# A change to a kernel

A Trainium2 kernel in Tile for eight cores. Each change is traced through the code before it is run; then its result is given, and at the end why.

## The inputs

From the reference program:

~~~python
kernel_name = 'mk_conv_preact_d2_conv_nhwc64_r2_232b6f'
~~~

The reference program's inputs, by name, type and shape, before any split over the cores:

~~~text
x: bfloat16 [8, 128, 128, 32]
L0_conv_w15: bfloat16 [5, 5, 96, 32]
L0_conv_b15: bfloat16 [32]
L0_conv_w25: bfloat16 [5, 5, 32, 32]
L0_conv_b25: bfloat16 [32]
L0_conv_w13: bfloat16 [3, 3, 96, 32]
L0_conv_b13: bfloat16 [32]
L0_conv_w23: bfloat16 [3, 3, 32, 32]
L0_conv_b23: bfloat16 [32]
L0_conv_w12: bfloat16 [2, 2, 96, 32]
L0_conv_b12: bfloat16 [32]
L0_conv_w22: bfloat16 [2, 2, 32, 32]
L0_conv_b22: bfloat16 [32]
L0_conv_wd1: bfloat16 [3, 3, 32, 32]
L0_conv_bd1: bfloat16 [32]
L0_conv_wd2: bfloat16 [3, 3, 32, 32]
L0_conv_bd2: bfloat16 [32]
L0_conv_wd3: bfloat16 [3, 3, 32, 32]
L0_conv_bd3: bfloat16 [32]
L0_conv_wca: bfloat16 [1, 1, 32, 96]
L0_conv_bca: bfloat16 [96]
L0_conv_wcb: bfloat16 [3, 3, 128, 32]
L0_conv_bcb: bfloat16 [32]
L0_conv_bn_gamma: bfloat16 [32]
L0_conv_bn_beta: bfloat16 [32]
L0_conv_bn_mean: bfloat16 [32]
L0_conv_bn_var: bfloat16 [32]
L0_conv_whf: bfloat16 [1, 1, 96, 32]
L0_conv_bhf: bfloat16 [32]
L1_conv_codebook: bfloat16 [512, 32]
~~~

## The kernel

This version passes the check below.

~~~python
import numpy as np
import concourse.bass as bass
import concourse.tile as tile
from concourse import mybir
from concourse.libnrt import (
    TRN2_NUM_CORES_PER_NODE as NODE,
    PhysicalAddress,
    get_dma_mask_from_physical,
    logical_to_physical_core_id,
)
AF = mybir.ActivationFunctionType
ALU = mybir.AluOpType
AX = mybir.AxisListType
F32 = mybir.dt.float32
F16 = mybir.dt.float16
BF16 = mybir.dt.bfloat16
I32 = mybir.dt.int32
U32 = mybir.dt.uint32
U16 = mybir.dt.uint16
def input_shard_spec():
    return {"x": (("core_a", "core_b", "hbm"), None, None, None)}
def _route(logical, parity):
    me = logical_to_physical_core_id(logical, parity, trn_type="TRN2")
    root = logical_to_physical_core_id(logical - logical % 8, parity, trn_type="TRN2")
    return me, root, get_dma_mask_from_physical(me, root)
LAYOUT16 = {}
LAYOUT32 = {}
def _consts():
    p = np.arange(128)
    c = p % 32
    b = p // 32
    eye32 = (c[:, None] == c[None, :]).astype(np.float32)
    parts16 = []
    def add16(name, a):
        a = np.asarray(a, np.float32).reshape(128, -1)
        off = sum(q.shape[1] for q in parts16)
        LAYOUT16[name] = (off, a.shape[1])
        parts16.append(a)
    vl = np.zeros((128, 64))
    vh = np.zeros((128, 64))
    for h2 in range(64):
        vl[2 * h2, h2] = vl[2 * h2 + 1, h2] = 0.5
        vh[2 * h2, h2], vh[2 * h2 + 1, h2] = -0.5, 0.5
    add16("VL", vl)
    add16("VH", vh)
    add16("ID", np.eye(128))
    sgn = np.array([[1, -1, -1, 1], [1, -1, 1, -1], [1, 1, -1, -1], [1, 1, 1, 1]], np.float32)
    m1 = np.zeros((128, 128))
    for pb in range(4):
        for pos in range(4):
            for ch in range(32):
                m1[32 * pb + ch, 32 * pos + ch] = 0.5 * sgn[pos, pb]
    add16("M1", m1)
    m3 = np.zeros((128, 4, 128))
    for g in range(4):
        for pos in range(4):
            for ch in range(32):
                m3[32 * g + ch, g, 32 * pos + ch] = 0.5
    add16("M3", m3)
    sel = np.zeros((128, 2, 64))
    for pos in range(4):
        i, j = pos // 2, pos % 2
        for ch in range(32):
            sel[32 * pos + ch, i, 32 * j + ch] = 1
    add16("SEL", sel)
    ca = np.zeros((128, 128))
    ca[p % 32 == 0] = 1
    ca[p % 32 == 1] = 4096
    add16("CA", ca)
    add16("CB", np.full((128, 128), 128.0))
    add16("CC", np.full((128, 128), 1.0 / 32.0))
    add16("RB", np.full((128, 512), -3072.0))
    add16("RC", np.tile(np.where(np.arange(512) < 256, np.arange(512) / 512.0, 0.5), (128, 1)))
    k16 = np.concatenate(parts16, 1).astype(np.float16)
    parts32 = []
    def add32(name, a):
        a = np.asarray(a, np.float32).reshape(128, -1)
        off = sum(q.shape[1] for q in parts32)
        LAYOUT32[name] = (off, a.shape[1])
        parts32.append(a)
    add32("A", 0.25 * eye32)
    add32("B", 0.5 * eye32 * (b[:, None] == 0))
    add32("ONES", np.ones((128, 128)))
    add32("NHALF", np.full((128, 128), -0.5))
    add32("eps3", np.full((128, 1), 1e-3))
    add32("pm5", np.full((128, 1), -0.5))
    add32("pp5", np.full((128, 1), 0.5))
    add32("nm2", np.where(b == 0, -2.0, 0.0))
    add32("mhl", np.where(b >= 2, 1.0, 0.0))
    add32("slh", np.where(b < 2, -0.5, 0.5))
    add32("mh", np.where(c == 0, 1.0, 0.0))
    add32("mB", np.where(c == 1, 3072.0, 0.0))
    k32 = np.concatenate(parts32, 1).astype(np.float32)
    return k16, k32
def kernel(tc, ins, outs):
    nc = tc.nc
    PSUM = bass.MemoryType.PSUM
    k16, k32 = _consts()
    d16 = nc.inline_tensor(k16)
    d32 = nc.inline_tensor(k32)
    V, S, G, T = nc.vector, nc.scalar, nc.gpsimd, nc.tensor
    I = {k.replace("L0_conv_", "").replace("L1_conv_", ""): v for k, v in ins.items()}
    mm = T.matmul
    pools = []
    def pool(name, **kw):
        cm = tc.tile_pool(name=name, **kw)
        p = cm.__enter__()
        pools.append(cm)
        return p
    sp = pool("sb", bufs=1)
    dp = pool("db", bufs=2)
    def sb(name, shape, dt):
        return sp.tile(shape, dt, name=name)
    xs = sp.tile([128, 4096], BF16, tag="big0", name="xs")
    xv = I["x"][0].rearrange("h w c -> h (w c)")
    c16 = sb("c16", list(k16.shape), F16)
    c32 = sb("c32", list(k32.shape), F32)
    def K16(n):
        o, l = LAYOUT16[n]
        return c16[:, o:o + l]
    def K32(n):
        o, l = LAYOUT32[n]
        return c32[:, o:o + l]
    TB = {5: 0, 3: 25, 2: 34}
    w1r = sb("w1r", [128, 38, 32], BF16)
    vec = sb("vec", [16, 128], BF16)
    w2 = sb("w2", [128, 38, 32], BF16)
    wd = sb("wd", [128, 27, 32], BF16)
    wca = sb("wca", [128, 128], BF16)
    wcb = sb("wcb", [128, 9, 32], BF16)
    whf = sb("whf", [128, 32], BF16)
    cbn = sb("cbn", [128, 4, 32], BF16)
    V.memset(vec[:], 40.0)
    V.memset(w1r[0:32], 0.0)
    V.memset(wca[:, 0:32], 0.0)
    V.memset(whf[0:32], 0.0)
    nc.sync.dma_start(xs[:, 0:1024], xv[:, 0:1024])
    nc.scalar.dma_start(c16[:, :256], d16[:, :256])
    nc.scalar.dma_start(xs[:, 1024:2048], xv[:, 1024:2048])
    nc.sync.dma_start(xs[:, 2048:3072], xv[:, 2048:3072])
    nc.scalar.dma_start(xs[:, 3072:4096], xv[:, 3072:4096])
    nc.sync.dma_start(c32[:], d32[:])
    for k in (2, 3, 5):
        nc.sync.dma_start(w1r[32:128, TB[k]:TB[k] + k * k, :], I["w1%d" % k].rearrange("a b i o -> i (a b) o"))
    nc.sync.dma_start(cbn[:], I["codebook"].rearrange("(k p) c -> p k c", p=128))
    names = ["b15", "b13", "b12", "b25", "b23", "b22", "bd1", "bd2", "bd3", "bcb", "bn_gamma", "bn_beta", "bn_mean", "bn_var", "bhf"]
    for r, n in enumerate(names):
        (nc.sync, G)[r % 2].dma_start(vec[r:r + 1, :].rearrange("p (q c) -> p q c", q=4), I[n][:].unsqueeze(0).broadcast_to([4, 32]).unsqueeze(0))
    G.dma_start(vec[15:16, 32:128], I["bca"][:].unsqueeze(0))
    for k in (2, 3, 5):
        for q in range(4):
            nc.sync.dma_start(w2[32 * q:32 * q + 32, TB[k]:TB[k] + k * k, :], I["w2%d" % k].rearrange("a b i o -> i (a b) o"))
    nc.sync.dma_start(c16[:, 256:], d16[:, 256:])
    nc.sync.dma_start(whf[32:128], I["whf"][0, 0])
    for l in range(3):
        for q in range(4):
            nc.sync.dma_start(wd[32 * q:32 * q + 32, 9 * l:9 * l + 9, :], I["wd%d" % (l + 1)].rearrange("a b i o -> i (a b) o"))
    for q in range(4):
        nc.sync.dma_start(wca[32 * q:32 * q + 32, 32:128], I["wca"][0, 0])
    nc.sync.dma_start(wcb[:], I["wcb"].rearrange("a b i o -> i (a b) o"))
    evs = [sb("ev%d" % w, [128, 8, 512], BF16) for w in range(7)]
    for e in evs:
        nc.sync.dma_start(e[:].rearrange("p r f -> p (r f)"), xv)
    def border(eng, t, p):
        R, C = t.shape[-2], t.shape[-1]
        eng.memset(t[:, 0:p, :], 0.0)
        eng.memset(t[:, R - p:R, :], 0.0)
        eng.memset(t[:, p:R - p, 0:p], 0.0)
        eng.memset(t[:, p:R - p, C - p:C], 0.0)
    H = sb("H", [128, 68, 68], F16)
    border(V, H, 2)
    Y = {k: sb("Y%d" % k, [128, 20, 68], F16) for k in (5, 3, 2)}
    for k in (2, 3, 5):
        border(V if k < 5 else G, Y[k], 2)
    Dg = sb("Dg", [128, 20, 68], F16)
    border(G, Dg, 2)
    Ds = [sb("Ds%d" % i, [128, 2, 12, 68], F16) for i in range(3)]
    for t in Ds:
        G.memset(t[:, :, 0:2], 0.0)
        G.memset(t[:, :, 10:12], 0.0)
        G.memset(t[:, :, 2:10, 0:2], 0.0)
        G.memset(t[:, :, 2:10, 66:68], 0.0)
    P = sb("P", [128, 66, 66], F16)
    border(G, P, 1)
    def powr(out, a, e):
        G.tensor_tensor(out, a, K32("pm5" if e < 0 else "pp5"), op=ALU.pow)
    lh = sp.tile([128, 64, 2, 32], F16, tag="big1", name="lh")
    xp = xs[:].rearrange("h (w j c) -> h w j c", j=2, c=32)
    for q in range(4):
        sl = slice(16 * q, 16 * q + 16)
        V.tensor_tensor(lh[:, sl, 0, :], xp[:, sl, 0, :], xp[:, sl, 1, :], op=ALU.add)
        V.tensor_tensor(lh[:, sl, 1, :], xp[:, sl, 1, :], xp[:, sl, 0, :], op=ALU.subtract)
    st = sb("st", [128, 8, 6], F32)
    vt = sb("vt", [128, 16], F32)
    with tc.tile_pool(name="ps1", bufs=1, space=PSUM) as pp:
        for q in range(8):
            ps = pp.tile([128, 512], F32, tag="dw", bufs=5, name="dw")
            for w in range(8):
                w2i = 8 * q + w
                for bd in range(4):
                    mm(ps[32 * bd:32 * bd + 32, 64 * w:64 * w + 64], lh[:, w2i, bd // 2, :], K16("VH" if bd % 2 else "VL"),
                       start=(w == 0), stop=(w == 7), skip_group_check=True)
            S.activation(H[:, 2:66, 2 + 8 * q:10 + 8 * q].rearrange("p h w -> p w h"), ps[:].rearrange("p (w h) -> p w h", w=8), AF.Identity)
            V.bn_stats(st[:, q, :], ps[:])
        mv = sb("mv", [128, 2], F32)
        V.bn_aggr(mv[:], st[:])
        ex = sb("ex", [128, 1], F32)
        V.scalar_tensor_tensor(ex[:], mv[:, 0:1], mv[:, 0:1], mv[:, 1:2], op0=ALU.mult, op1=ALU.add)
        pst = pp.tile([128, 2], F32, tag="sm", bufs=2, name="pst")
        mm(pst[:, 0:1], K32("A"), ex[:], start=True, stop=True, skip_group_check=True)
        mm(pst[:, 1:2], K32("B"), mv[:, 0:1], start=True, stop=True, skip_group_check=True)
        sm = sb("sm", [128, 2], F32)
        V.tensor_copy(sm[:], pst[:])
        vv = sb("vv", [128, 1], F32)
        V.scalar_tensor_tensor(vv[:], sm[:, 1:2], sm[:, 1:2], sm[:, 0:1], op0=ALU.mult, op1=ALU.subtract)
        V.tensor_scalar(vv[:], vv[:], -1.0, 1e-5, op0=ALU.mult, op1=ALU.add)
        rs = sb("rs", [128, 1], F32)
        powr(rs[:], vv[:], -0.5)
        w1 = sb("w1", [128, 38, 32], F16)
        V.tensor_scalar(w1[:, 0:25], w1r[:, 0:25], rs[:], None, op0=ALU.mult)
        V.tensor_scalar(w1[:, 25:38], w1r[:, 25:38], rs[:], None, op0=ALU.mult)
    def lrelu(dst, u):
        V.scalar_tensor_tensor(dst, u, 0.3, u, op0=ALU.mult, op1=ALU.max)
    hs = sb("hs", [128, 1], F32)
    hfn = sp.tile([128, 64, 64], F16, tag="big2", name="hfn")
    dg = sb("dg", [128, 1], F32)
    M1s = sb("M1s", [128, 128], F16)
    M2 = sb("M2", [128, 4, 32], F16)
    bhp = sb("bhp", [128, 1], F32)
    bds = sb("bds", [128, 3], F32)
    sg = sb("sg", [128, 2], F32)
    vb = sb("vb", [128, 1], F32)
    def small():
        V.tensor_scalar(hs[:], sm[:, 1:2], K32("nm2"), rs[:], op0=ALU.mult, op1=ALU.mult)
        G.tensor_scalar(hfn[:], H[:, 2:66, 2:66], rs[:], hs[:], op0=ALU.mult, op1=ALU.add)
        V.tensor_scalar(dg[:], K32("mhl"), rs[:], 1.0, op0=ALU.mult, op1=ALU.add)
        V.tensor_scalar(M1s[:], K16("M1"), dg[:], None, op0=ALU.mult)
        for q in range(4):
            V.tensor_scalar(M2[:, q, :], whf[:], -0.5 if q < 2 else 0.5, None, op0=ALU.mult)
        V.tensor_scalar(bhp[:], vt[:, 14:15], K32("slh"), None, op0=ALU.mult)
        for l, e in enumerate((3, 5, 7)):
            V.tensor_scalar(bds[:, l:l + 1], vt[:, 6 + l:7 + l], 2.0 ** -e, None, op0=ALU.mult)
        V.tensor_tensor(vb[:], vt[:, 13:14], K32("eps3"), op=ALU.add)
        powr(vb[:], vb[:], -0.5)
        V.tensor_tensor(sg[:, 0:1], vb[:], vt[:, 10:11], op=ALU.mult)
        V.tensor_tensor(sg[:, 1:2], vt[:, 9:10], vt[:, 12:13], op=ALU.subtract)
        V.tensor_scalar(sg[:, 1:2], sg[:, 1:2], sg[:, 0:1], vt[:, 11:12], op0=ALU.mult, op1=ALU.add)
    cbT = sb("cbT", [128, 512], F32)
    cbq = sb("cbq", [128, 512], F32)
    tab = sb("tab", [128, 1536, 2], BF16)
    cmx = sb("cmx", [128, 2], F32)
    nq = sb("nq", [128, 512], F32)
    cbe = sb("cbe", [128, 4, 2, 8, 16], BF16)
    def codebook_a(pc):
        cbr = sb("cbr", [128, 4, 4, 32], BF16)
        for q in range(4):
            V.tensor_copy(cbr[:, :, q, :], cbn[:])
        for q in range(8):
            G.tensor_copy(cbe[:, :, :, q, :], cbn[:].rearrange("p k (q e) -> p k e q", e=2))
        for k in range(4):
            mm(pc[:, 128 * k:128 * k + 128], cbr[:, k].rearrange("p q c -> p (q c)"), K16("ID"), start=(k == 0), stop=(k == 3), skip_group_check=True)
        V.tensor_copy(cbT[:], pc[:])
        V.tensor_tensor(cbq[:], cbT[:], cbT[:], op=ALU.mult)
        V.tensor_tensor(cbT[:, 256:], cbT[:, 256:], cbT[:, :256], op=ALU.subtract)
        G.memset(tab[:, 0:512], 0.0)
        G.memset(tab[:, 1024:1536], 0.0)
    def codebook_b(ztile1):
        for e in range(2):
            pt = ztile1()
            for k in range(4):
                mm(pt[:, 128 * k:128 * k + 128], cbe[:, k, e].rearrange("p q c -> p (q c)"), K16("ID"), start=(k == 0), stop=(k == 3), skip_group_check=True)
            S.activation(tab[:, 512:1024, e], pt[:], AF.Identity)
        pn = ztile1()
        mm(pn[:], K32("NHALF")[0:32, :], cbq[0:32, :], start=True, stop=True)
        V.tensor_copy(nq[:], pn[:])
        V.tensor_reduce(cmx[:, 0:1], nq[:], axis=AX.X, op=ALU.min)
        V.tensor_scalar(cmx[:, 0:1], cmx[:, 0:1], -1.0, 1e-30, op0=ALU.mult, op1=ALU.add)
        V.tensor_scalar(cmx[:, 1:2], cmx[:, 0:1], 2.0, None, op0=ALU.mult)
        V.tensor_tensor(nq[:, 256:], nq[:, 256:], nq[:, :256], op=ALU.subtract)
    xf = sp.tile([128, 4, 64, 16], F16, tag="big0", name="xf")
    xg = sp.tile([128, 64, 64], F16, tag="big1", name="xg")
    st2 = sb("st2", [128, 8, 6], F32)
    am16 = sb("am16", [128, 512], F16)
    am = sb("am", [128, 3], F32)
    with tc.tile_pool(name="ps2", bufs=1, space=PSUM, reuse_waits="tile") as pp:
        def ztile1():
            return pp.tile([128, 512], F32, tag="z", bufs=8, name="z")
        def ztile():
            return [ztile1() for _ in range(4)]
        def halo_g(D, up=True):
            for g in range(4):
                if g > 0 and up:
                    V.tensor_copy(D[32 * g:32 * g + 32, 0:2, 2:66], D[32 * g - 32:32 * g, 16:18, 2:66])
                if g < 3:
                    G.tensor_copy(D[32 * g:32 * g + 32, 18:20, 2:66], D[32 * g + 32:32 * g + 64, 2:4, 2:66])
        def halo_s(D):
            def qd(c):
                return D[32 * c:32 * c + 32]
            for a in (0, 2):
                V.tensor_copy(qd(a + 1)[:, :, 0:2, 2:66], qd(a)[:, :, 8:10, 2:66])
                V.tensor_copy(qd(a)[:, :, 10:12, 2:66], qd(a + 1)[:, :, 2:4, 2:66])
                G.tensor_copy(qd(a)[:, 1, 0:2, 2:66], qd(a + 1)[:, 0, 8:10, 2:66])
                G.tensor_copy(qd(a + 1)[:, 0, 10:12, 2:66], qd(a)[:, 1, 2:4, 2:66])
            V.tensor_copy(qd(2)[:, 0, 0:2, 2:66], qd(1)[:, 1, 8:10, 2:66])
            V.tensor_copy(qd(1)[:, 1, 10:12, 2:66], qd(2)[:, 0, 2:4, 2:66])
        def evac(pz, bias, scale):
            us = [dp.tile([128, 512], F16, tag="u2%d" % b, name="u2") for b in range(2)]
            for p in range(2):
                q = slice(64 * p, 64 * p + 64)
                S.activation(us[0][q], pz[2 * p][q], AF.Identity, bias=bias[q], scale=scale)
                V.tensor_scalar(us[1][q], pz[2 * p + 1][q], scale, bias[q], op0=ALU.mult, op1=ALU.add)
            return us
        def conv1(k, bi, extra=None):
            ps = [ztile1(), ztile1()]
            o = {5: 2, 3: 1, 2: 0}[k]
            for h in range(2):
                for t in range(k * k):
                    dy, dx = t // k - o, t % k - o
                    for g in range(4):
                        r0 = 2 + 16 * g + 8 * h + dy
                        mm(ps[h][32 * g:32 * g + 32, :], w1[:, TB[k] + t, :], H[:, r0:r0 + 8, 2 + dx:66 + dx],
                           start=(t == 0), stop=(t == k * k - 1), skip_group_check=True)
            if extra:
                extra()
            for h in range(2):
                u = dp.tile([128, 512], F16, tag="u1", name="u1")
                S.activation(u[:], ps[h][:], AF.Identity, bias=vt[:, bi:bi + 1])
                lrelu(Y[k][:, 2 + 8 * h:10 + 8 * h, 2:66], u[:].rearrange("p (a b) -> p a b", a=8))
            halo_g(Y[k], up=k != 2)
        def pvec():
            pv = ztile1()[:, 0:16]
            mm(pv, vec[:], K16("ID")[0:16, 0:16], start=True, stop=True)
            V.tensor_copy(vt[:], pv)
            small()
        conv1(2, 2, pvec)
        conv1(3, 1)
        codebook_a(ztile1())
        conv1(5, 0)
        codebook_b(ztile1)
        def conv2(k):
            pz = ztile()
            o = {5: 2, 3: 1, 2: 0}[k]
            for t in range(k * k):
                dy, dx = t // k - o, t % k - o
                for h in range(2):
                    for g in range(4):
                        c = 2 * (g // 2) + h
                        r0 = 2 + 8 * h + dy
                        mm(pz[g][32 * c:32 * c + 32, :], w2[32 * g:32 * g + 32, TB[k] + t, :],
                           Y[k][32 * g:32 * g + 32, r0:r0 + 8, 2 + dx:66 + dx],
                           start=(t == 0), stop=(t == k * k - 1), skip_group_check=True)
            return evac(pz, vt[:, {5: 3, 3: 4, 2: 5}[k]:{5: 4, 3: 5, 2: 6}[k]], 1.0)
        def strips(D, s):
            return D[:, s, 2:10, 2:66]
        def r8(ap):
            return ap.rearrange("p (a b) -> p a b", a=8)
        u = conv2(2)
        v2 = sb("v2", [128, 2, 512], F16)
        for b in range(2):
            lrelu(v2[:, b], u[b][:])
        u = conv2(3)
        for b in range(2):
            v3 = dp.tile([128, 512], F16, tag="v3", name="v3")
            lrelu(v3[:], u[b][:])
            V.tensor_tensor(strips(Ds[0], b), r8(v3[:]), r8(v2[:, b]), op=ALU.add)
        halo_s(Ds[0])
        u = conv2(5)
        for b in range(2):
            lrelu(strips(Ds[1], b), r8(u[b][:]))
        halo_s(Ds[1])
        def tap(l, pz, D, strip, h, t, start, stop):
            dy, dx = 2 * (t // 3 - 1), 2 * (t % 3 - 1)
            for c in range(4):
                if strip:
                    g = 2 * (c // 2) + h
                    rhs = D[32 * c:32 * c + 32, h, 2 + dy:10 + dy, 2 + dx:66 + dx]
                else:
                    g = 2 * (c // 2) + h
                    rhs = D[32 * c:32 * c + 32, 2 + 8 * h + dy:10 + 8 * h + dy, 2 + dx:66 + dx]
                mm(pz[c][32 * g:32 * g + 32, :], wd[32 * c:32 * c + 32, 9 * l + t, :], rhs, start=start, stop=stop, skip_group_check=True)
        UP, MID, DN = (0, 1, 2), (3, 4, 5), (6, 7, 8)
        pz = ztile()
        for t in range(9):
            for h in range(2):
                tap(0, pz, Ds[0], True, h, t, t == 0, False)
        for h in range(2):
            for t in MID:
                tap(0, pz, Ds[1], True, h, t, False, False)
        for t in UP + DN:
            for h in range(2):
                tap(0, pz, Ds[1], True, h, t, False, t == 8)
        u = evac(pz, bds[:, 0:1], 2.0 ** -3)
        for b in range(2):
            lrelu(Dg[:, 2 + 8 * b:10 + 8 * b, 2:66], r8(u[b][:]))
        halo_g(Dg)
        pz = ztile()
        for t in MID:
            tap(1, pz, Dg, False, 0, t, t == 3, False)
        for a, b in ((MID, DN), (UP, UP), (DN, ())):
            for i in range(3):
                tap(1, pz, Dg, False, 1, a[i], a[i] == 3, a[i] == 8)
                if b:
                    tap(1, pz, Dg, False, 0, b[i], False, b[i] == 2)
        u = evac(pz, bds[:, 1:2], 2.0 ** -2)
        for b in range(2):
            lrelu(strips(Ds[2], b), r8(u[b][:]))
        halo_s(Ds[2])
        pz = ztile()
        for h in range(2):
            for t in MID:
                tap(2, pz, Ds[2], True, h, t, t == 3, False)
        for t in UP + DN:
            for h in range(2):
                tap(2, pz, Ds[2], True, h, t, False, t == 8)
        u = evac(pz, bds[:, 2:3], 2.0 ** -2)
        d3 = sb("d3", [128, 1024], F16)
        for b in range(2):
            lrelu(d3[:, 512 * b:512 * b + 512], u[b][:])
        S.preload_act_table(AF.Sigmoid)
        for h in range(2):
            pz = ztile()
            for g in range(4):
                mm(pz[g][:], wca[32 * g:32 * g + 32, :], d3[32 * g:32 * g + 32, 512 * h:512 * h + 512], start=True, stop=True)
            al = [dp.tile([128, 512], F16, tag="al%d" % g, name="al") for g in range(4)]
            for g in range(4):
                S.activation(al[g][:], pz[g][:], AF.Sigmoid, bias=vt[:, 15:16], scale=2.0 ** 7)
                r0 = 16 * g + 8 * h
                V.tensor_tensor(P[:, 1 + r0:9 + r0, 1:65], al[g][:].rearrange("p (a b) -> p a b", a=8), hfn[:, r0:r0 + 8, :], op=ALU.mult)
        S.preload_act_table(AF.Silu)
        m3 = K16("M3").rearrange("p (g n) -> p g n", g=4)
        pL = sb("pL", [128, 1024], F16)
        def x1_high(px, h):
            for g in range(4):
                r0 = 16 * g + 8 * h
                mm(px[g][:], M1s[:], H[:, 2 + r0:10 + r0, 2:66], start=True, stop=False)
                mm(px[g][:], M2[:].rearrange("p q c -> p (q c)"), P[:, 1 + r0:9 + r0, 1:65], start=False, stop=False)
        def x1_low(px, h):
            for g in range(4):
                r0 = 16 * g + 8 * h
                q = 4 * h + g
                ps = px[g][:]
                ch = xf[:, g, :, 8 * h:8 * h + 8]
                mm(ps, m3[:, g, :], pL[:, 512 * h:512 * h + 512], start=False, stop=True)
                S.activation(ch.rearrange("p w h -> p h w"), ps.rearrange("p (h w) -> p h w", h=8), AF.Identity, bias=bhp[:])
                V.bn_stats(st2[:, q, :], ps)
                if q in (2, 5):
                    V.tensor_reduce(am[:, q // 5:q // 5 + 1], ch, axis=AX.XY, op=ALU.max, apply_absolute_value=True)
                elif q == 0:
                    S.activation(am16[:], ps, AF.Abs, bias=bhp[:])
                else:
                    xa = dp.tile([128, 512], F16, tag="xa", name="xa")
                    S.activation(xa[:], ps, AF.Abs, bias=bhp[:])
                    V.tensor_tensor(am16[:], am16[:], xa[:], op=ALU.max)
                G.tensor_copy(xg[:, :, r0:r0 + 8], ch)
        def gated(h, ts):
            for t in ts:
                dy, dx = t // 3 - 1, t % 3 - 1
                for g in range(4):
                    r0 = 1 + 16 * g + 8 * h + dy
                    mm(pc[h][32 * g:32 * g + 32, :], wcb[:, t, :], P[:, r0:r0 + 8, 1 + dx:65 + dx],
                       start=(t == 3), stop=(t == 8), skip_group_check=True)
        def silu(h):
            S.activation(pL[:, 512 * h:512 * h + 512], pc[h][:], AF.Silu, bias=sg[:, 1:2], scale=sg[:, 0:1])
        px0 = ztile()
        x1_high(px0, 0)
        pc = [ztile1(), ztile1()]
        gated(0, MID + UP + DN)
        silu(0)
        gated(1, MID)
        x1_low(px0, 0)
        gated(1, UP + DN)
        silu(1)
        px1 = ztile()
        x1_high(px1, 1)
        x1_low(px1, 1)
    with tc.tile_pool(name="ps3", bufs=1, space=PSUM, reuse_waits="tile") as pp:
        mv2 = sb("mv2", [128, 3], F32)
        V.bn_aggr(mv2[:, 0:2], st2[:])
        V.tensor_tensor(mv2[:, 0:1], mv2[:, 0:1], bhp[:], op=ALU.add)
        V.scalar_tensor_tensor(mv2[:, 1:2], mv2[:, 0:1], mv2[:, 0:1], mv2[:, 1:2], op0=ALU.mult, op1=ALU.add)
        pst = pp.tile([128, 2, 512], F32, tag="sc", bufs=4, name="pst2")[:, 0, 0:2]
        mm(pst, K32("A"), mv2[:, 0:2], start=True, stop=True)
        V.tensor_reduce(am[:, 2:3], am16[:], axis=AX.X, op=ALU.max)
        s2 = sb("s2", [128, 2], F32)
        V.tensor_copy(s2[:], pst)
        v2 = sb("v2s", [128, 1], F32)
        V.scalar_tensor_tensor(v2[:], s2[:, 0:1], s2[:, 0:1], s2[:, 1:2], op0=ALU.mult, op1=ALU.subtract)
        V.tensor_scalar(v2[:], v2[:], -1.0, 1e-5, op0=ALU.mult, op1=ALU.add)
        rs2 = sb("rs2", [128, 1], F32)
        powr(rs2[:], v2[:], -0.5)
        nm = sb("nm", [128, 1], F32)
        V.tensor_scalar(nm[:], s2[:, 0:1], -1.0, None, op0=ALU.mult)
        V.tensor_reduce(mv2[:, 2:3], am[:], axis=AX.X, op=ALU.max)
        ab = sb("ab", [128, 2], F32)
        V.scalar_tensor_tensor(ab[:, 0:1], nm[:], s2[:, 0:1], mv2[:, 2:3], op0=ALU.max, op1=ALU.add)
        xcs = {}
        def centre(W, eng):
            xcs[W] = dp.tile([128, 4, 128], F16, tag="xc", name="xc")
            eng.tensor_scalar(xcs[W][:], xf[:, :, 8 * W:8 * W + 8, :].rearrange("p s w h -> p s (w h)"), s2[:, 0:1], None, op0=ALU.subtract)
        centre(0, V)
        centre(1, V)
        V.tensor_scalar(ab[:, 0:1], ab[:, 0:1], rs2[:], None, op0=ALU.mult)
        V.tensor_tensor(ab[:, 1:2], ab[:, 0:1], ab[:, 0:1], op=ALU.mult)
        pr = pp.tile([128, 2, 512], F32, tag="sc", bufs=4, name="pr")[:, 0, 0:1]
        mm(pr, K32("ONES"), ab[:, 1:2], start=True, stop=True)
        r2 = sb("r2", [128, 1], F32)
        V.tensor_scalar(r2[:], pr, cmx[:, 1:2], None, op0=ALU.mult)
        powr(r2[:], r2[:], 0.5)
        sc = sb("sc", [128, 1], F32)
        V.tensor_scalar(sc[:], r2[:], cmx[:, 0:1], 1.0 / 32000.0, op0=ALU.add, op1=ALU.mult)
        V.reciprocal(sc[:], sc[:])
        rc = sb("rc", [128, 1], F32)
        V.tensor_tensor(rc[:], rs2[:], sc[:], op=ALU.mult)
        cbs = sb("cbs", [128, 512], F16)
        S.activation(cbs[:], cbT[:], AF.Copy, scale=rc[:])
        mhs = sb("mhs", [128, 1], F32)
        V.tensor_tensor(mhs[:], K32("mh"), sc[:], op=ALU.mult)
        rA = sb("rA", [128, 512], F16)
        V.tensor_scalar(rA[:], nq[:], mhs[:], K32("mB"), op0=ALU.mult, op1=ALU.add)
        ident = K16("ID")
        sel = K16("SEL").rearrange("p (i n) -> p i n", i=2)
        ixs = [sb("ix%d" % i, [128, 17], U16) for i in range(2)]
        for t in ixs:
            V.memset(t[:], 512)
        evs.append(sp.tile([128, 8, 512], BF16, tag="big2", name="ev7"))
        nc.sync.dma_start(evs[7][:].rearrange("p r f -> p (r f)"), xv)
        obs = [sb("ob%d" % w, [128, 512], BF16) for w in range(8)]
        ov = outs[0].rearrange("r (h i) w c -> i h r (w c)", i=2)
        gts = {}
        tasks = [(W, s4, i) for W in range(8) for s4 in range(4) for i in range(2)]
        slot, keys = {}, {}
        def steps(n, step):
            W, s4, i = tasks[n]
            for j in range(2):
                q = 64 * i + 32 * j
                out = slot[n][:, j, :]
                if step == 0:
                    mm(out, xcs[W][q:q + 32, s4, :], cbs[q:q + 32, :], start=True, stop=False)
                elif step == 1:
                    mm(out, K16("CA")[q:q + 32, :], rA[q:q + 32, :], start=False, stop=False)
                elif step == 2:
                    mm(out, K16("CB")[q:q + 32, :], K16("RB")[q:q + 32, :], start=False, stop=False)
                else:
                    mm(out, K16("CC")[q:q + 32, :], K16("RC")[q:q + 32, :], start=False, stop=True)
        def fold(n):
            W, s4, i = tasks[n]
            rl = dp.tile([128, 2, 256], F32, tag="rl", bufs=3, name="rl")
            S.activation(rl[:], slot[n][:, :, 256:512], AF.Relu)
            for j in range(2):
                kc = 8 * j + 4 * i + s4
                V.tensor_tensor_reduce(dp.tile([128, 256], BF16, tag="junk", bufs=6, name="junk")[:], slot[n][:, j, 0:256], rl[:, j], 1.0, -1e9, ALU.add, ALU.max, keys[W][:, kc:kc + 1])
        def gather(W, key):
            ki = dp.tile([128, 16], I32, tag="ki", name="ki")
            V.tensor_scalar(ki[:], key[:], 512.0, None, op0=ALU.mult)
            ix = ixs[W % 2]
            V.tensor_scalar(ix[:, 0:16], ki[:].bitcast(U16).rearrange("p (n e) -> p n e", e=2)[:, :, 0], 511, 512, op0=ALU.bitwise_and, op1=ALU.bitwise_or)
            gt = dp.tile([128, 257], U32, tag="gt", name="gt")
            G.indirect_copy(gt[:], tab[:].rearrange("p n e -> p (n e)").bitcast(U32), ix[:], i_know_this_is_slow=True)
            gts[W] = gt
        def emit(W, cc):
            po = pp.tile([128, 2, 512], F32, tag="sc", bufs=4, name="po")[:, 0]
            for g in range(8):
                for i in range(2):
                    mm(po[64 * i:64 * i + 64, 64 * g:64 * g + 64], xg[:, 8 * W + g, :], sel[:, i, :],
                       start=(g == 0), stop=False, skip_group_check=True)
            gb = gts[W][:].bitcast(BF16)[:, 0:512].rearrange("p (j n e) -> p j n e", j=2, e=2)
            pov = po.rearrange("p (g j q e) -> p j e g q", g=8, j=2, e=2)
            for j in range(2):
                for e in range(2):
                    mm(pov[:, j, e], gb[:, j, :, e], ident, start=False, stop=(j == 1 and e == 1), skip_group_check=True)
            S.activation(obs[W][:], po, AF.Identity)
            for arm in tc.SwitchCoreId([mybir.EngineType.Pool], n=4 * NODE):
                rank, parity = arm.logical % 8, arm.node_id_4 & 1
                me, root, mask = _route(arm.logical, parity)
                assert me == arm.pa.phys
                dst = PhysicalAddress.from_phys(root)
                cc.remote_dma(evs[W][:, rank, :], obs[W][:], remote_sem=cc.sems[W], pid=dst.pnc, routing_id=dst.rid, dma_engine_mask=mask)
                if rank == 0:
                    total = sum(_route(arm.logical + r, parity)[2].bit_count() for r in range(8))
                    cc.wait_inc(cc.sems[W], total, acquire=[evs[W][:]])
        def store(W):
            for i in range(2):
                nc.sync.dma_start(ov[i][:, :, 512 * W:512 * W + 512], evs[W][64 * i:64 * i + 64])
        with tc.collective(replica_groups=[list(range(8))], shared_outs=[e[:] for e in evs], sems=8) as cc:
            for n in range(len(tasks) + 1):
                if n < len(tasks):
                    W = tasks[n][0]
                    if n % 8 == 0:
                        keys[W] = dp.tile([128, 16], F32, tag="key", name="key")
                    if n % 8 == 2 and 1 <= W < 7:
                        centre(W + 1, G)
                    slot[n] = pp.tile([128, 2, 512], F32, tag="sc", bufs=4, name="sc")
                for a in range(2):
                    if n > 0:
                        steps(n - 1, 2 + a)
                    if n < len(tasks):
                        steps(n, a)
                if n > 0:
                    fold(n - 1)
                    W = tasks[n - 1][0]
                    if n % 8 == 0:
                        gather(W, keys[W])
                    if n % 8 == 5 and W > 0:
                        emit(W - 1, cc)
                        store(W - 1)
            emit(7, cc)
            store(7)
    for cm_ in reversed(pools):
        cm_.__exit__(None, None, None)
~~~

## The check

Each version is built for the chip and then run in the instruction-level simulator with its race detector on. The run must end, and the outputs must be finite and agree with the reference within bounds. A version can fail by a data race, a semaphore race, a deadlock, NaN or inf, wrong values, a read of memory that it has not written, or a refusal by the build. The simulator fills memory that was never written with NaN and refuses most reads of bytes that still belong to an earlier tile. Tile gives a tile its slot at its first write; tiles of one tag take their slots in the order in which the code first writes them, while other ready work may be reordered; a deadlock over slots is found when the kernel is built.

## Change 1, to the kernel above

~~~diff
--- before.py
+++ after.py
@@ -478,7 +478,7 @@
         V.bn_aggr(mv2[:, 0:2], st2[:])
         V.tensor_tensor(mv2[:, 0:1], mv2[:, 0:1], bhp[:], op=ALU.add)
         V.scalar_tensor_tensor(mv2[:, 1:2], mv2[:, 0:1], mv2[:, 0:1], mv2[:, 1:2], op0=ALU.mult, op1=ALU.add)
-        pst = pp.tile([128, 2, 512], F32, tag="sc", bufs=4, name="pst2")[:, 0, 0:2]
+        pst = pp.tile([128, 512], F32, tag="po", bufs=1, name="pst2")[:, 0:2]
         mm(pst, K32("A"), mv2[:, 0:2], start=True, stop=True)
         V.tensor_reduce(am[:, 2:3], am16[:], axis=AX.X, op=ALU.max)
         s2 = sb("s2", [128, 2], F32)
@@ -497,11 +497,11 @@
         def centre(W, eng):
             xcs[W] = dp.tile([128, 4, 128], F16, tag="xc", name="xc")
             eng.tensor_scalar(xcs[W][:], xf[:, :, 8 * W:8 * W + 8, :].rearrange("p s w h -> p s (w h)"), s2[:, 0:1], None, op0=ALU.subtract)
+        V.tensor_scalar(ab[:, 0:1], ab[:, 0:1], rs2[:], None, op0=ALU.mult)
+        V.tensor_tensor(ab[:, 1:2], ab[:, 0:1], ab[:, 0:1], op=ALU.mult)
         centre(0, V)
         centre(1, V)
-        V.tensor_scalar(ab[:, 0:1], ab[:, 0:1], rs2[:], None, op0=ALU.mult)
-        V.tensor_tensor(ab[:, 1:2], ab[:, 0:1], ab[:, 0:1], op=ALU.mult)
-        pr = pp.tile([128, 2, 512], F32, tag="sc", bufs=4, name="pr")[:, 0, 0:1]
+        pr = pp.tile([128, 512], F32, tag="D", bufs=3, name="pr")[:, 0:1]
         mm(pr, K32("ONES"), ab[:, 1:2], start=True, stop=True)
         r2 = sb("r2", [128, 1], F32)
         V.tensor_scalar(r2[:], pr, cmx[:, 1:2], None, op0=ALU.mult)
@@ -520,7 +520,8 @@
         ident = K16("ID")
         sel = K16("SEL").rearrange("p (i n) -> p i n", i=2)
         ixs = [sb("ix%d" % i, [128, 17], U16) for i in range(2)]
-        for t in ixs:
+        ixh = [sb("ixh%d" % i, [128, 9], U16) for i in range(2)]
+        for t in ixs + ixh:
             V.memset(t[:], 512)
         evs.append(sp.tile([128, 8, 512], BF16, tag="big2", name="ev7"))
         nc.sync.dma_start(evs[7][:].rearrange("p r f -> p (r f)"), xv)
@@ -529,59 +530,69 @@
         gts = {}
         tasks = [(W, s4, i) for W in range(8) for s4 in range(4) for i in range(2)]
         slot, keys = {}, {}
-        def steps(n, step):
+        def steps(n, step, half):
             W, s4, i = tasks[n]
-            for j in range(2):
+            for j in ((0, 1), (1, 0))[half]:
                 q = 64 * i + 32 * j
-                out = slot[n][:, j, :]
-                if step == 0:
-                    mm(out, xcs[W][q:q + 32, s4, :], cbs[q:q + 32, :], start=True, stop=False)
-                elif step == 1:
-                    mm(out, K16("CA")[q:q + 32, :], rA[q:q + 32, :], start=False, stop=False)
-                elif step == 2:
-                    mm(out, K16("CB")[q:q + 32, :], K16("RB")[q:q + 32, :], start=False, stop=False)
-                else:
-                    mm(out, K16("CC")[q:q + 32, :], K16("RC")[q:q + 32, :], start=False, stop=True)
+                d = j ^ half
+                out = slot[n][d][:, 256 * j:256 * j + 256]
+                cols = slice(256 * d, 256 * d + 256)
+                lhs, rhs = (
+                    (xcs[W][q:q + 32, s4, :], cbs[q:q + 32, cols]),
+                    (K16("CA")[q:q + 32, :], rA[q:q + 32, cols]),
+                    (K16("CB")[q:q + 32, :], K16("RB")[q:q + 32, cols]),
+                    (K16("CC")[q:q + 32, :], K16("RC")[q:q + 32, cols]),
+                )[step]
+                mm(out, lhs, rhs, start=(step == 0 and half == 0), stop=(step == 3), skip_group_check=True)
+        def column(W, s4, i, j):
+            return 8 * j + 4 * i + s4 if W < 7 else 8 * (s4 // 2) + 4 * j + 2 * i + s4 % 2
         def fold(n):
             W, s4, i = tasks[n]
             rl = dp.tile([128, 2, 256], F32, tag="rl", bufs=3, name="rl")
-            S.activation(rl[:], slot[n][:, :, 256:512], AF.Relu)
+            S.activation(rl[:], slot[n][1][:].rearrange("p (j n) -> p j n", j=2), AF.Relu)
             for j in range(2):
-                kc = 8 * j + 4 * i + s4
-                V.tensor_tensor_reduce(dp.tile([128, 256], BF16, tag="junk", bufs=6, name="junk")[:], slot[n][:, j, 0:256], rl[:, j], 1.0, -1e9, ALU.add, ALU.max, keys[W][:, kc:kc + 1])
-        def gather(W, key):
+                kc = column(W, s4, i, j)
+                V.tensor_tensor_reduce(dp.tile([128, 256], BF16, tag="junk", bufs=6, name="junk")[:], slot[n][0][:, 256 * j:256 * j + 256], rl[:, j], 1.0, -1e9, ALU.add, ALU.max, keys[W][:, kc:kc + 1])
+        def gather(key, c0, nc_, ix):
             ki = dp.tile([128, 16], I32, tag="ki", name="ki")
-            V.tensor_scalar(ki[:], key[:], 512.0, None, op0=ALU.mult)
-            ix = ixs[W % 2]
-            V.tensor_scalar(ix[:, 0:16], ki[:].bitcast(U16).rearrange("p (n e) -> p n e", e=2)[:, :, 0], 511, 512, op0=ALU.bitwise_and, op1=ALU.bitwise_or)
+            V.tensor_scalar(ki[:, 0:nc_], key[:, c0:c0 + nc_], 512.0, None, op0=ALU.mult)
+            V.tensor_scalar(ix[:, 0:nc_], ki[:].bitcast(U16).rearrange("p (n e) -> p n e", e=2)[:, 0:nc_, 0], 511, 512, op0=ALU.bitwise_and, op1=ALU.bitwise_or)
+            n = {16: 257, 8: 131}[nc_]
             gt = dp.tile([128, 257], U32, tag="gt", name="gt")
-            G.indirect_copy(gt[:], tab[:].rearrange("p n e -> p (n e)").bitcast(U32), ix[:], i_know_this_is_slow=True)
-            gts[W] = gt
-        def emit(W, cc):
-            po = pp.tile([128, 2, 512], F32, tag="sc", bufs=4, name="po")[:, 0]
+            G.indirect_copy(gt[:, 0:n], tab[:].rearrange("p n e -> p (n e)").bitcast(U32), ix[:, 0:nc_ + 1], i_know_this_is_slow=True)
+            return gt
+        def emit(W, gt, cc, part=None):
+            po = pp.tile([128, 512], F32, tag="po", bufs=1, name="po")
+            rows, p0, hs = (64, 0, 0) if part is None else (32, 64 * part, 32 * part)
             for g in range(8):
                 for i in range(2):
-                    mm(po[64 * i:64 * i + 64, 64 * g:64 * g + 64], xg[:, 8 * W + g, :], sel[:, i, :],
+                    q = p0 + rows * i
+                    mm(po[q:q + rows, 64 * g:64 * g + 64], xg[:, 8 * W + g, hs:hs + rows], sel[:, i, :],
                        start=(g == 0), stop=False, skip_group_check=True)
-            gb = gts[W][:].bitcast(BF16)[:, 0:512].rearrange("p (j n e) -> p j n e", j=2, e=2)
-            pov = po.rearrange("p (g j q e) -> p j e g q", g=8, j=2, e=2)
+            span = slice(p0, p0 + 2 * rows)
+            gb = gt[:].bitcast(BF16)[:, 0:8 * rows].rearrange("p (j n e) -> p j n e", j=2, e=2)
+            pov = po[span].rearrange("p (g j q e) -> p j e g q", g=8, j=2, e=2)
             for j in range(2):
                 for e in range(2):
                     mm(pov[:, j, e], gb[:, j, :, e], ident, start=False, stop=(j == 1 and e == 1), skip_group_check=True)
-            S.activation(obs[W][:], po, AF.Identity)
+            S.activation(obs[W][span], po[span], AF.Identity)
+            sem = cc.sems[W if part is None else 7 + part]
             for arm in tc.SwitchCoreId([mybir.EngineType.Pool], n=4 * NODE):
                 rank, parity = arm.logical % 8, arm.node_id_4 & 1
                 me, root, mask = _route(arm.logical, parity)
                 assert me == arm.pa.phys
                 dst = PhysicalAddress.from_phys(root)
-                cc.remote_dma(evs[W][:, rank, :], obs[W][:], remote_sem=cc.sems[W], pid=dst.pnc, routing_id=dst.rid, dma_engine_mask=mask)
+                cc.remote_dma(evs[W][span, rank, :], obs[W][span], remote_sem=sem, pid=dst.pnc, routing_id=dst.rid, dma_engine_mask=mask)
                 if rank == 0:
                     total = sum(_route(arm.logical + r, parity)[2].bit_count() for r in range(8))
-                    cc.wait_inc(cc.sems[W], total, acquire=[evs[W][:]])
-        def store(W):
+                    cc.wait_inc(sem, total, acquire=[evs[W][span]])
             for i in range(2):
-                nc.sync.dma_start(ov[i][:, :, 512 * W:512 * W + 512], evs[W][64 * i:64 * i + 64])
-        with tc.collective(replica_groups=[list(range(8))], shared_outs=[e[:] for e in evs], sems=8) as cc:
+                if part is None:
+                    nc.sync.dma_start(ov[i][:, :, 512 * W:512 * W + 512], evs[W][64 * i:64 * i + 64])
+                else:
+                    q = p0 + 32 * i
+                    (nc.sync, nc.scalar)[i].dma_start(ov[i][32 * part:32 * part + 32, :, 512 * W:512 * W + 512], evs[W][q:q + 32])
+        with tc.collective(replica_groups=[list(range(8))], shared_outs=[e[:] for e in evs], sems=9) as cc:
             for n in range(len(tasks) + 1):
                 if n < len(tasks):
                     W = tasks[n][0]
@@ -589,21 +600,24 @@
                         keys[W] = dp.tile([128, 16], F32, tag="key", name="key")
                     if n % 8 == 2 and 1 <= W < 7:
                         centre(W + 1, G)
-                    slot[n] = pp.tile([128, 2, 512], F32, tag="sc", bufs=4, name="sc")
+                    slot[n] = [pp.tile([128, 512], F32, tag="R", bufs=4, name="R"), pp.tile([128, 512], F32, tag="D", bufs=3, name="D")]
                 for a in range(2):
-                    if n > 0:
-                        steps(n - 1, 2 + a)
-                    if n < len(tasks):
-                        steps(n, a)
+                    for half in range(2):
+                        if n > 0:
+                            steps(n - 1, 2 + a, half)
+                        if n < len(tasks):
+                            steps(n, a, half)
                 if n > 0:
                     fold(n - 1)
                     W = tasks[n - 1][0]
-                    if n % 8 == 0:
-                        gather(W, keys[W])
-                    if n % 8 == 5 and W > 0:
-                        emit(W - 1, cc)
-                        store(W - 1)
-            emit(7, cc)
-            store(7)
+                    if W < 7 and n % 8 == 0:
+                        gts[W] = gather(keys[W], 0, 16, ixs[W % 2])
+                    if W == 7 and n % 4 == 0:
+                        part = n % 8 == 0
+                        gts[7 + part] = gather(keys[W], 8 * part, 8, ixh[part])
+                    if n % 8 == 4 and W > 0:
+                        emit(W - 1, gts[W - 1], cc)
+            emit(7, gts[7], cc, 0)
+            emit(7, gts[8], cc, 1)
     for cm_ in reversed(pools):
         cm_.__exit__(None, None, None)
~~~

### Trace

1. Hunks in order.
 - `pst2` moves from tag `sc` to tag `po` (one bank, bufs=1).
 - `ab` arithmetic moves ahead of `centre(0, V)`; `pr` moves to tag `D` (one bank, bufs=3).
 - `ixh`, two [128,9] U16 tiles, join the memset to 512.
 - `steps` gains `half`; a slot is now an `R` bank and a `D` bank, each with both j halves in 256 columns.
 - `column` renumbers keys for W=7; `fold` reads the new layout.
 - `gather` takes a column range, and may write 131 words from 9 index columns.
 - `emit` takes `gt` and `part`, uses tag `po`, picks a semaphore, slices partitions and absorbs the stores; `sems=9`.
 - The main loop runs halves, gathers W=7 twice, and emits at n%8==4.

2. PSUM space. Old: `sc` was two banks times four, 8 banks. New: R 4 + D 3 + po 1 = 8 banks. `pst2` is read by `V.tensor_copy(s2...)` before the first `po`, and `pr` by the `r2` line before its D bank is reused. It fits exactly.

3. The moved `ab` lines. `ab[:,0:1]` is written by the `scalar_tensor_tensor` above, and `rs2` by `powr`. `centre` needs only `xf` and `s2`. All producers still come first.

4. Coverage of `steps`. Half 0: j=0 gives d=0, columns 0:256 of R; j=1 gives d=1, columns 256:512 of D. Half 1, order (1,0): j=1 gives d=0, R 256:512; j=0 gives d=1, D 0:256. All four (j,d) pairs occur once per step, and `cols` picks the matching half of `cbs`, `rA`, `RB`, `RC`. Operands have K=32, M=128, N=256.

5. Is a partial sum lost by `start`? `start` is true only for step 0, half 0: j=0 clears R, j=1 clears D, over all four quadrants. Half 1 of step 0 finds clear bits in its columns and overwrites; steps 1 to 3 find set bits and add. The Trainium skill, "PSUM — Partial Sum Buffer", names this idiom: `first_mm` on the first matmul in the bank only, groups on disjoint columns. No sum is lost in traced order.

6. Does one bank now take writes from two row tiles at once? Each bank formerly took only row tile 64i+32j. Now R takes rows 64i (call A) and 64i+32 (B). The same skill page says different row tiles must not access one bank at the same time.
 - Trip n=0, a=0: A→R, B→D, B→R, A→D. Then a=1: A→R, B→D, B→R, A→D.
 - B→R uses the same row tile as B→D before it, so it streams after B→D. B→D started no earlier than A→R and has equal length. The Trainium skill, "TensorE: Matmul & The Clock Gate", says matmuls start and end in program order. So A→R has ended.
 - A→D follows B→R in start order, and B→R waited for B→D: ended.
 - Next A→R waits for A→D on row tile A, which started after B→R: ended. Next B→D starts after that A→R, so A→D has ended.
 - Middle trip, n=9: task 8 (rows 0, 32) and task 9 (rows 64, 96) alternate half by half in different banks. The order within each task is unchanged.
 - Last, n=64: only task 63, rows 64 and 96, same pattern.
 As written, the reversed pair `((0, 1), (1, 0))` separates the row tiles. What remains: ready work may be reordered. If a D slot were late, task n's C→R and D-row→R could be placed side by side. D(n-3) is freed by the Relu of three tasks back, well before use in ordinary flow. The printed lines do not make this certain either way, so it stays a residual risk.

7. Readers against writers in banks. `S.activation` reads only the D bank, and `V.tensor_tensor_reduce` only the R bank with `rl` in SBUF: one PSUM tensor input. ACT and DVE no longer share a bank in `fold`. Reuse of R at n+4 waits for both V reads; reuse of D at n+3 waits for the ACT read.

8. Key columns. W<7 keeps 8j+4i+s4. W=7: s4=0,1 cover 0..7 as 4j+2i+s4%2; s4=2,3 cover 8..15. Tasks 56..59 are s4=0,1. At n=60, `fold(59)` has run and `part` is False, so columns 0:8 are complete. At n=64 `part` is True, columns 8:16. At n=56 W is 6, giving the full gather. No column is read unwritten.

9. Gather bounds. Full: 17 columns times 16 partitions is 272 indices, 257 outputs. Half: 9×16=144 indices, 131 outputs. Outputs 128..130 use column 8, which `ixh` keeps at 512, inside the 1536 rows of `tab`. `ki[:,0:8]` is written and only 0:8 is read. `emit` reads 8*32=256 BF16, that is 128 words, below 131. Does the order match? Position is 64j+32i+16(s4%2)+h; `gb` splits j at 64 words, leaving n=32i+local h, placed at p0+n. The `xg` matmul uses q=p0+32i and rows hs=32·part. These agree.

10. `gt` has two slots. At n=60 `gts[7]` takes the slot of `gts[5]`, whose `emit(5)` ran at n=52. At n=64 `gts[8]` takes that of `gts[6]`, emitted at n=60. `gts[0]` is emitted at n=12. Closed.

11. `emit` starts. Full: i=0 clears quadrants 0–1, i=1 clears 2–3. Part 0: output partitions 0:32 and 32:64; part 1: 64:96 and 96:128; each g=0 clears its own quadrant. `pov` covers the 64-partition span with M=64. The K=128 operands use every row tile, so no concurrency with `steps`. The ACT copy reads `po[span]`, all written; bufs=1 makes the next `po` wait for that read.

12. Semaphores. W 0..6 use sems 0..6, part 0 uses 7, part 1 uses 8: nine distinct, matching `sems=9`. Each gets eight senders and one wait with the mask total, so no increment of part 1 can meet part 0's wait.

13. Stores. Part 0 waits for `evs[7][0:64]` and stores partitions 0:32 on sync and 32:64 on scalar. Part 1's arrivals land in 64:128, disjoint. DRAM rows 32·part..+32 for each i are disjoint, and the union covers 64 rows per i. `obs[7]` halves are disjoint too.

14. Deadlock question. On root, Pool waits for arrivals that need each sender's own work; the earlier emit at n=12, 20, …, 60 follows its gather in Pool order. `po` is released by ACT, independent of the remote wait. No cycle appears.

15. Weighing. No certain fault was met. The riskiest new access is two row tiles writing one R or D bank; the line `for j in ((0, 1), (1, 0))[half]` with the half loop closes it in written order, and reordering leaves some chance of a bank conflict. The forecast is a pass, with that conflict as the main alternative.

Verdict before the run: it passes the check (chance of passing: 72 in 100).

### Result

The version failed with a data race.

~~~text
concourse.bass_interp.WorkerRaceCondition: Worker process crashed during simulation: 1 (exit code 1), 2 (exit code 1), 3 (exit code 1), 4 (exit code 1), 5 (exit code 1), 6 (exit code 1), 7 (exit code 1), 8 (exit code 1)
Worker 1 raised bass_rust.PsumBankConflict: PSUM bank conflict (core 0): PE WRITE(R_1939) and the earlier PE WRITE(R_1939) both use PSUM bank 4, partitions 0-31, and nothing orders them: the earlier instruction is PE instruction #2577 and engine PE is only synchronized with PE instructions through #2575. PSUM collision: two Tensor Engine matmuls from different row tiles (stationary operands at SBUF partitions 0 and 32, tiling mode 32x128) write the same PSUM bank quadrant (partitions 0-127 and 0-127) without ordering. The PE array runs different row tiles of one tiling mode concurrently; on tr [cut]
Prior Instruction I-1941 :  PE Matmult wait:S[Activation_88]>=53 out=[dt.float32@R_1939_set:[[512, 128], [1, 256]]] in=[dt.float16@cbs_1911_set:[[512, 32], [1, 256]], dt.float16@xc_1897_set:[[512, 32], [1, 128]]] start_tensor_calc=True stop_tensor_calc=False tile_size=(32, 128) tile_position=(0, 0) ldweights=False  layer=timed_kernel
Current Instruction I-1943 :  PE Matmult out=[dt.float32@R_1939_set+256:[[512, 128], [1, 256]]] in=[dt.float16@cbs_1911_set+16384:[[512, 32], [1, 256]], dt.float16@xc_1897_set+16384:[[512, 32], [1, 128]]] start_tensor_calc=False stop_tensor_calc=False tile_size=(32, 128) tile_position=(32, 0) ldweights=False  layer=timed_kernel
Prior Instruction Traceback:
File "kernel.py", line 609, in kernel
steps(n, a, half)
File "kernel.py", line 546, in steps
mm(out, lhs, rhs, start=(step == 0 and half == 0), stop=(step == 3), skip_group_check=True)
~~~

## Trying a fix

The message names two matmuls into one R tile, core 0. I-1941 writes columns 0:256 from stationary rows 0; I-1943 writes 256:512 from rows 32. For task 0 these are `half` 0, `j` 0 and `half` 1, `j` 1: `d = j ^ half` is 0 both times. The earlier one is PE #2577, while PE is synchronized only through #2575. Trace step 6 inferred an end from the D matmul between them; queue order and the reversed pair give no synchronization. The change's bank split by `d` set it off, and D has the mirror case. Each bank needs one row tile until its readers finish. Pairing two `s4` values on one row tile supplies that and keeps the R/D split; reordering `j` would not. `tasks`, `steps` and `fold` must agree.

~~~diff
--- before.py
+++ after.py
@@ -529,12 +529,11 @@
         ov = outs[0].rearrange("r (h i) w c -> i h r (w c)", i=2)
         gts = {}
-        tasks = [(W, s4, i) for W in range(8) for s4 in range(4) for i in range(2)]
+        tasks = [(W, s2i, g) for W in range(8) for s2i in range(2) for g in range(4)]
         slot, keys = {}, {}
         def steps(n, step, half):
-            W, s4, i = tasks[n]
-            for j in ((0, 1), (1, 0))[half]:
-                q = 64 * i + 32 * j
-                d = j ^ half
-                out = slot[n][d][:, 256 * j:256 * j + 256]
+            W, s2i, g = tasks[n]
+            s4, q = 2 * s2i + half, 32 * g
+            for d in range(2):
+                out = slot[n][d][:, 256 * half:256 * half + 256]
                 cols = slice(256 * d, 256 * d + 256)
                 lhs, rhs = (
@@ -548,9 +547,9 @@
             return 8 * j + 4 * i + s4 if W < 7 else 8 * (s4 // 2) + 4 * j + 2 * i + s4 % 2
         def fold(n):
-            W, s4, i = tasks[n]
+            W, s2i, g = tasks[n]
             rl = dp.tile([128, 2, 256], F32, tag="rl", bufs=3, name="rl")
             S.activation(rl[:], slot[n][1][:].rearrange("p (j n) -> p j n", j=2), AF.Relu)
             for j in range(2):
-                kc = column(W, s4, i, j)
+                kc = column(W, 2 * s2i + j, g // 2, g % 2)
                 V.tensor_tensor_reduce(dp.tile([128, 256], BF16, tag="junk", bufs=6, name="junk")[:], slot[n][0][:, 256 * j:256 * j + 256], rl[:, j], 1.0, -1e9, ALU.add, ALU.max, keys[W][:, kc:kc + 1])
         def gather(key, c0, nc_, ix):
~~~

Every matmul of a task now uses rows 32g, so its R and D banks each see one row tile; neighbouring tasks use other banks, and reuse waits for the readers. The first matmul in each bank still clears it. Eight tasks per W remain, and tasks 56 to 59 fill key columns 0:8. PSUM stays at eight banks. The main remaining risk is a fault hidden in the split `emit`, such as its semaphores or partial acquire; a pass is likelier. Chance of passing: 82 in 100.

The patched version passed the check.

The run confirms that one row tile per R and D bank satisfies the check, with the split `emit`; the patched version was not run on a chip. The patch cures the fault and keeps the R/D split. It gives up alternating two row tiles inside one task; neighbouring tasks still use different ones. "For task 0" is likely, but it is inferred from the code: the message names no task. The sentence "Each bank needs one row tile until its readers finish" is stricter than the rule: two row tiles may write one bank quadrant in turn if a real wait orders them. No other place needs mending.

## Why change 1 failed

The deciding rule comes from the message and the PSUM skill page: different row tiles of one tiling mode must not write the same quadrant of one bank together, and software must order them. Disjoint columns do not help. Before the change, `slot[n][:, j, :]` gave each `j`, and so each row tile, a bank of its own.

Chip harm is unclear. The skill measures error 1004 for racing row tiles at four or more columns. Whether the one matmul in between keeps these two apart is not run.

The trace in hindsight. Step 6 went wrong. It found the exact pair, then closed it with "So A→R has ended", and closed the later pairs the same way; step 15 repeats this when it says the half loop "closes it in written order". The cited TensorE page orders starts with starts and ends with ends, and has the drain of one matmul overlap the fill of the next. So B→R coming behind B→D does not show that B→D, or A→R, has ended. The alternation was taken as a wait, and the remaining risk was put on reordering, though the written order itself fails.

The printed code showed the safe form: `conv2` and `tap` keep one row tile per `pz` bank, and the patched version does the same for each R and D bank.

Step 14 also errs in saying Pool waits for arrivals. By default `cc.wait_inc` executes nothing, and later accesses to the acquired buffer wait.

To carry over. When a change packs matmuls with K below 128 into shared PSUM banks, list the row tile of every write to each bank quadrant. Two different row tiles of one tiling mode in one bank quadrant need a real wait or an explicit drain between them; disjoint columns or an intervening matmul do not satisfy the checker.
